# A change to a kernel

A Trainium2 kernel in raw Bass. Each change is traced through the code before it is run; then its result is given, and at the end why.

## The inputs

From the reference program:

~~~python
kernel_name = 'mk_perceiver_d2_seqx_r8_c7b535'
~~~

The reference program's inputs, by name, type and shape:

~~~text
x: float32 [64, 32, 256]
ctx_2048: float32 [64, 257, 256]
mask_1xSxS2_ff0: float32 [1, 32, 257]
L0_xattn_Wq: float32 [256, 2048]
L0_xattn_bq: float32 [2048]
L0_xattn_Wk: float32 [256, 512]
L0_xattn_bk: float32 [512]
L0_xattn_Wv: float32 [256, 512]
L0_xattn_bv: float32 [512]
L0_xattn_Wo: float32 [2048, 256]
L0_xattn_qn_w: float32 [128]
L0_xattn_kn_w: float32 [128]
L0_attn_Wq: float32 [256, 256]
L0_attn_k_weight: float32 [512, 256]
L0_attn_v_weight: float32 [512, 256]
L0_attn_Wg: float32 [256, 256]
L0_attn_Wout: float32 [256, 256]
L0_ffn_gate_w: float32 [8, 256]
L0_ffn_w1: float32 [8, 128, 256]
L0_ffn_w2: float32 [8, 256, 128]
L0_ffn_w3: float32 [8, 128, 256]
L0_ffn_ws1: float32 [128, 256]
L0_ffn_ws2: float32 [256, 128]
L0_ffn_ws3: float32 [128, 256]
L1_xattn_ln_w: float32 [256]
L1_xattn_ln_b: float32 [256]
L1_xattn_wq: float32 [2048, 256]
L1_xattn_wq_scale: float32 []
L1_xattn_q_in_scale: float32 [256]
L1_xattn_wqx: float32 [2048, 256]
L1_xattn_wqx_scale: float32 []
L1_xattn_qx_in_scale: float32 [256]
L1_xattn_wk: float32 [1024, 256]
L1_xattn_wk_scale: float32 []
L1_xattn_k_in_scale: float32 [256]
L1_xattn_wv: float32 [1024, 256]
L1_xattn_wv_scale: float32 []
L1_xattn_v_in_scale: float32 [256]
L1_xattn_w_kv_x: float32 [2048, 256]
L1_xattn_qln_w: float32 [128]
L1_xattn_qln_b: float32 [128]
L1_xattn_kln_w: float32 [128]
L1_xattn_kln_b: float32 [128]
L1_xattn_qxln_w: float32 [128]
L1_xattn_qxln_b: float32 [128]
L1_xattn_kxln_w: float32 [128]
L1_xattn_kxln_b: float32 [128]
L1_xattn_wproj: float32 [256, 4096]
L1_xattn_proj_w_scale: float32 []
L1_xattn_proj_in_scale: float32 []
L1_xattn_proj_smooth: float32 [4096]
L1_attn_wq: float32 [256, 256]
L1_attn_wk: float32 [256, 256]
L1_attn_wv: float32 [256, 256]
L1_attn_wo: float32 [256, 256]
L1_attn_lambda_q1: float32 [8]
L1_attn_lambda_k1: float32 [8]
L1_attn_lambda_q2: float32 [8]
L1_attn_lambda_k2: float32 [8]
L1_attn_subln_w: float32 [16]
L1_ffn_SU_ug: float32 [256]
L1_ffn_SU_dp: float32 [1024]
L1_ffn_Wscale_ug: float32 [2048]
L1_ffn_Wscale_dp: float32 [256]
L1_ffn_W_up: float32 [1024, 256]
L1_ffn_W_gate: float32 [1024, 256]
L1_ffn_W_down: float32 [256, 1024]
~~~

## The kernel

This version passes the check below. Parts that the changes do not touch are left out, as marked.

~~~python
import math
from contextlib import ExitStack
import concourse.bass as bass
from concourse import mybir
F32 = mybir.dt.float32
BF16 = mybir.dt.bfloat16
U16 = mybir.dt.uint16
U32 = mybir.dt.uint32
F32R = mybir.dt.float32r
I32 = mybir.dt.int32
ALU = mybir.AluOpType
ACT = mybir.ActivationFunctionType
# ... lines 13 to 16 left out
S = 32
SE = 257
BT = P // S
# ... lines 20 to 27 left out
class Part(ExitStack):
# ... lines 29 to 31 left out
    def semaphore(self, name):
# ... lines 33 to 43 left out
class Signal:
    def __init__(self, ctx, nc, name, per, unit=1):
        self.sem = ctx.semaphore(name)
        self.per, self.unit, self.name = per, unit, name
    def prime(self, eng):
        eng.sem_inc(self.sem, self.per * self.unit)
    def now(self, i, k):
        assert 1 <= k <= self.per, (self.name, k, self.per)
        return i * (self.per * self.unit) + (self.per + k) * self.unit
# ... lines 53 to 55 left out
    def after(self, i, k):
        return self.now(i, k) if k >= 1 else self.before(i, k + self.per)
# ... lines 58 to 64 left out
def cross_attention(nc, d, X, ident, layer, tiles, begin=None, after=None):
    L1 = layer == 1
    G = 8 if L1 else 4
# ... lines 68 to 79 left out
    with Part(nc) as ctx:
# ... lines 81 to 87 left out
        if L1:
            queries, yc = after
# ... lines 90 to 171 left out
        gate = ctx.semaphore(n + "gate")
# ... lines 173 to 192 left out
        k_done = sig("k_projected", BT * G)
        k_raw = sig("k_copied", BT * G)
        k_sq = sig("k_squared", BT * G)
# ... lines 196 to 244 left out
        def _(sp):
# ... lines 246 to 273 left out
                             ).then_inc(out_weights, 16)
            def load_context(i, b):
                sp.wait_ge(pc_copied.sem, pc_copied.before(i, HC * (b + 1)))
                sp.dma_start(cT[:, b, :, :], d["ctxT"][i * BT + b].rearrange("c p n -> p c n")
                             ).then_inc(ctx_in[b].sem, 16)
                sp.dma_start(cn[:, b, :, :], d["ctx"][i * BT + b][0:LAST, :].rearrange("(c p) n -> p c n", p=P)
                             ).then_inc(ctx_in[b].sem, 16)
            def send_last(i, b, nxt):
                if not nxt:
                    sp.wait_ge(last_back.sem, last_back.after(i, b - 1))
                sp.wait_ge(last_turned.sem, last_turned.now(i, b + 1))
                sp.dma_start(last_row[b % 2].rearrange("(v a q) -> a v q", v=UNITS, a=4),
                             last_rows[S - 1:P:S, :].rearrange("a (v q) -> a v q", v=UNITS)
                             ).then_inc(last_sent.sem, 16)
            def fetch_last(i, b, nxt):
                if not nxt:
                    sp.wait_ge(pc_copied.sem, pc_copied.after(i, HC * (b + 1 - NLAST)))
                sp.wait_ge(last_sent.sem, last_sent.now(i, b + 1))
                sp.dma_start(last[:, b % NLAST, :], last_row[b % 2].unsqueeze(0).to_broadcast([P, UNITS * P])
                             ).then_inc(last_back.sem, 16)
            def tile(i, first, nxt):
                if L1 and not first:
                    load_core_output(i - 1)
                for b in range(BT):
                    if L1 and first and b == 2:
                        load_out_weights(1)
                    send_last(i, b, nxt)
                    if b == 0 and not first:
                        load_context(i, BT - 1)
                    if b > 0 and nxt:
                        load_context(i + 1, b - 1)
                    fetch_last(i, b, nxt)
            load_context(0, 0)
            if not L1:
                sp.dma_start(X[:, 1:tiles, :], x_rows[:, 1:tiles, :]).then_inc(tokens_loaded, 16)
            sp.dma_start(wv[:], d["wv"].rearrange("(c p) n -> p c n", p=P)).then_inc(late_weights, 16)
            if L1:
                load_out_weights(0)
            else:
                sp.dma_start(wo[:], d["wo"].rearrange("(h p) n -> p h n", p=P)).then_inc(late_weights, 16)
            for b in range(1, BT):
                load_context(0, b)
            tile(0, True, True)
            with sp.Fori(1, tiles - 1) as i:
                tile(i, False, True)
            tile(tiles - 1, False, False)
            if L1:
                load_core_output(tiles - 1)
        NLOADS = 2 if L1 else 3
        @block.tensor
        def _(pe):
            for s in (xt_done, q_done, qt_done, k_done, ss_done, s_done, pt_done, pc_done, v_done, y_done):
                s.prime(pe)
            if not L1:
                pe.wait_ge(begin[2], 16 * 2)
            def transpose_tokens(t):
                pe.wait_ge(xn_done.sem, xn_done.now(t, 1))
                for c in range(HC):
                    m = pe.transpose(PC[1][:, c * P:(c + 1) * P], xn[:, c * P:(c + 1) * P], ident[:])
                m.then_inc(xt_done.sem, 1)
            def project_query(t, k):
                if k == 0:
                    x_ready = xq_done if L1 else xt_copied
                    pe.wait_ge(x_ready.sem, x_ready.now(t, 1))
                    pe.wait_ge(xt_copied.sem, xt_copied.now(t, 1))
                for c in range(HC):
                    if L1:
                        for j in range(2):
                            m = pe.matmul(QB[k][:, :], xnT[:, c, :], wq[j][:, c, k * 512:(k + 1) * 512],
                                          start=c == 0 and j == 0, stop=c == HC - 1 and j == 1)
                    else:
                        m = pe.matmul(QB[k][:, :], xnT[:, c, :], wq[:, c, k * 512:(k + 1) * 512],
                                      start=c == 0, stop=c == HC - 1)
                m.then_inc(q_done.sem, 1)
            def transpose_query(t, k):
                pe.wait_ge(qn_done.sem, qn_done.now(t, k + 1))
                for h in range(4):
                    m = pe.transpose(TB[k][:, h * P:(h + 1) * P], qn[:, 4 * k + h, :], ident[:])
                m.then_inc(qt_done.sem, 1)
            def project_key(t, b, g):
                j = b * G + g
# ... lines 355 to 360 stand in the diff
                m.then_inc(k_done.sem, 1)
            def sum_squares(t, b, y):
                pe.wait_ge(k_sq.sem, k_sq.now(t, b * G + 4 * (y + 1)))
                pe.wait_ge(k_log.sem, k_log.after(t, b * NG + y))
                for a in range(4):
                    m = pe.matmul(SSb[a * S:(a + 1) * S, 0:SE], ones[:], sq[:, (4 * y + a) % SQ, :], start=True, stop=True)
                m.then_inc(ss_done.sem, 1)
            def scores(t, b, v):
                y, j = v // J, v % J
                if v == 0:
                    pe.wait_ge(qT_ready.sem, qT_ready.now(t, b + 1))
                pe.wait_ge(k_raw.sem, k_raw.now(t, b * G + 4 * (y + 1)))
                pe.wait_ge(s_read.sem, s_read.after(t, UNITS * b + v - 1))
                for a in range(4):
                    g = 4 * y + a
                    m = pe.matmul(Sb[v % 2][a * S:(a + 1) * S, 0:KW], qT[:, b, J * g + j, :], kT[:, g, :],
                                  start=True, stop=True)
                m.then_inc(s_done.sem, 1)
            def transpose_probs(t, b, p):
                pe.wait_ge(pn_done.sem, pn_done.now(t, UNITS * b + 2 * p + 2))
                pe.wait_ge(pt_copied.sem, pt_copied.after(t, 2 * b + p))
                for v in range(2):
                    for c in range(KC):
                        at = v * KC + c
                        m = pe.transpose(PTb[:, at * P:(at + 1) * P], pr[:, 2 * p + v, c * P:(c + 1) * P], ident[:])
                m.then_inc(pt_done.sem, 1)
            def weigh_context(t, b):
                pe.wait_ge(pt_copied.sem, pt_copied.now(t, 2 * (b + 1)))
                pe.wait_ge(pc_copied.sem, pc_copied.after(t, HC * b))
                for h in range(HC):
                    for c in range(KC):
                        m = pe.matmul(PC[h][:, :], cn[:, b, c, h * P:(h + 1) * P], pT[:, c, :],
                                      start=c == 0, stop=c == KC - 1)
                    m.then_inc(pc_done.sem, 1)
            def project_values(t, b):
                pe.wait_ge(pc_copied.sem, pc_copied.now(t, HC * (b + 1)))
                for g in range(G):
                    for c in range(HC):
                        w = pcT[:, c, 0, :].rearrange("p (j a q) -> p a j q", j=J, a=4)[:, g]
                        m = pe.matmul(PC[0][:, g * P:(g + 1) * P].rearrange("p (j q) -> p j q", j=J),
                                      wv[:, c, g * HD:(g + 1) * HD], w, start=c == 0, stop=c == HC - 1)
                m.then_inc(v_done.sem, 1)
            def project_value_pair(t, p):
                pe.wait_ge(pc_copied.sem, pc_copied.now(t, HC * 2 * (p + 1)))
                for z in range(NG):
                    wide = PC[z][:, :].rearrange("p (b a j q) -> p a b j q", b=2, a=4, j=J)
                    for a in range(4):
                        g = 4 * z + a
                        for c in range(HC):
                            w = pcT[:, c, :, z * J * P:(z + 1) * J * P].rearrange("p b (j a q) -> p a b j q", j=J, a=4)
                            m = pe.matmul(wide[:, a], wv[:, c, g * HD:(g + 1) * HD], w[:, a],
                                          start=c == 0, stop=c == HC - 1)
                    m.then_inc(v_done.sem, 1)
            def project_out(t, hs):
                if hs[0] == 0:
                    pe.wait_ge(o_copied.sem, o_copied.now(t, BT))
                for h in hs:
                    if L1:
                        for j in range(2):
                            m = pe.matmul(PC[1][:, 0:H], oT[:, h, :], wo[j][:, h, :], start=h == 0 and j == 0,
                                          stop=h == NH - 1 and j == 1)
                    else:
                        m = pe.matmul(PC[1][:, 0:H], oT[:, h, :], wo[:, h, :], start=h == 0, stop=h == NH - 1)
                if hs[-1] == NH - 1:
                    m.then_inc(y_done.sem, 1)
            def first_piece(i, s, cur, prev, nxt):
                if s == 0 and nxt:
                    project_query(i + 1, 0)
                if s == LATE_SLOT and nxt:
                    if L1:
                        pe.wait_ge(q_in.sem, q_in.now(i + 1, 2))
                        if prev:
                            pe.wait_ge(v_read.sem, v_read.now(i - 1, 4))
                    project_query(i + 1, 2)
                if s == OUT_SLOT:
                    if L1 and cur:
                        pe.wait_ge(pc_copied.sem, pc_copied.now(i, HC))
                    if prev:
                        project_out(i - 1, range(0, NH // 2))
                    if nxt:
# ... lines 441 to 513 left out
                first_piece(i, s, cur, prev, nxt)
                if cur and L1 and s < 3:
                    project_key(i, s, 7)
                second_piece(i, s, cur, prev, nxt)
                if cur:
                    if L1:
                        sum_squares(i, s, 1)
                    scores(i, s, 2)
                    scores(i, s, 3)
                for t, b in back(i, s, 1, cur, prev):
                    banks_free(i, s, t, b, cur, prev, nxt)
                    weigh_context(t, b)
            def tile(i, cur, prev, nxt):
                for s in slots(cur):
                    slot(i, s, cur, prev, nxt)
                if L1 and not prev:
                    pe.wait_ge(out_split, 2)
            transpose_tokens(0)
            for k in range(4):
                if k >= 2:
                    pe.wait_ge(q_in.sem, q_in.now(0, k - 1))
                if L1:
                    pe.wait_ge(queries_split, k + 1)
                elif k == 0:
                    pe.wait_ge(query_weights, 16)
                project_query(0, k)
            for k in range(4):
                if k == 0:
                    pe.wait_ge(q_in.sem, q_in.now(0, 4))
                if k in (1, 3):
                    pe.wait_ge(qt_copied.sem, qt_copied.now(0, k // 2 + 1))
                transpose_query(0, k)
            pe.wait_ge(qt_copied.sem, qt_copied.now(0, 4))
            pe.wait_ge(ready, 1)
            pe.wait_ge(key_weights, 16)
            run(pe, tile)
        @block.scalar
        def _(act):
            if not L1:
                xt_copied.prime(act)
            for s in (q_sq, q_log, q_rs, qt_copied, k_sq, k_log, k_rs, e_done, pn_done, ln_log, ln_rs):
                s.prime(act)
            if not L1:
                k_raw.prime(act)
            act.preload_act_table_set(EXPLN)
            act.wait_ge(ready, 1)
            def rsqrt_tokens(t):
                act.wait_ge(ln_agg.sem, ln_agg.now(t, 1))
                act.activation(lr[:], mv[:, 1:2], ACT.Ln, bias=eps_ln[:], scale=1.0 + 1e-5 if L1 else 1.0
                               ).then_inc(ln_log.sem, 1)
                act.wait_ge(ln_log.sem, ln_log.now(t, 1))
                act.activation(lr[:], lr[:], ACT.Exp, scale=-0.5).then_inc(ln_rs.sem, 1)
            def copy_tokens(t):
                act.wait_ge(xt_done.sem, xt_done.now(t, 1))
                act.wait_ge(q_done.sem, q_done.before(t, 4))
                act.activation(xnT[:], PC[1][:, 0:H].rearrange("p (c t) -> p c t", c=HC), ACT.Copy
                               ).then_inc(xt_copied.sem, 1)
            def square_query(t, k):
                act.wait_ge(q_in.sem, q_in.now(t, k + 1))
                act.wait_ge(q_sum.sem, q_sum.after(t, k - 1))
                act.activation(qsq[:, k % 2, :, :], qn[:, 4 * k:4 * k + 4, :], ACT.Square).then_inc(q_sq.sem, 1)
            def rsqrt_query(t, k):
                hs = slice(8 * k, 8 * k + 8)
                act.wait_ge(q_sum.sem, q_sum.now(t, 2 * k + 2))
                act.activation(qr[:, hs], qss[:, hs], ACT.Ln, bias=eps_h[:], scale=1.0 / HD).then_inc(q_log.sem, 1)
                act.wait_ge(q_log.sem, q_log.now(t, k + 1))
                act.activation(qr[:, hs], qr[:, hs], ACT.Exp, scale=-0.5).then_inc(q_rs.sem, 1)
            def copy_query(t, k):
                act.wait_ge(qt_done.sem, qt_done.now(t, k + 1))
                act.wait_ge(qT_ready.sem, qT_ready.before(t, BT))
                src = TB[k][:, :].rearrange("p (h b q) -> p h b q", h=4, b=BT)
                dst = qTn[:, :, 4 * k:4 * k + 4, :].rearrange("p b h q -> p h b q")
                if L1:
                    act.activation(dst, src, ACT.Identity, scale=qscale[:], bias=qbias[:]).then_inc(qt_copied.sem, 1)
                else:
                    act.activation(dst, src, ACT.Copy, scale=qscale[:]).then_inc(qt_copied.sem, 1)
            def key(t, b, g):
                j = b * G + g
                if g < SQ:
                    act.wait_ge(ss_done.sem, ss_done.after(t, NG * (b - 1) + g // 4 + 1))
# ... lines 594 to 600 stand in the diff
                act.wait_ge(s_done.sem, s_done.after(t, UNITS * b))
                act.activation(kT[:, g, :], Kb[j % 2][:, 0:SE], ACT.Identity, bias=bkv[:, 0, g:g + 1]
                               ).then_inc(k_raw.sem, 1)
                act.activation(sq[:, g, :], Kb[j % 2][:, 0:SE], ACT.Square, bias=bkv[:, 0, g:g + 1]
                               ).then_inc(k_sq.sem, 1)
            def rsqrt_key(t, b, y):
                r = rs[:, y, :]
                act.wait_ge(ss_done.sem, ss_done.now(t, b * NG + y + 1))
                act.wait_ge(top_done.sem, top_done.after(t, UNITS * (b - 1) + J * (y + 1)))
                act.activation(r, SSb[:, 0:SE], ACT.Ln, bias=eps_h[:]).then_inc(k_log.sem, 1)
                act.wait_ge(k_log.sem, k_log.now(t, b * NG + y + 1))
                act.activation(r, r, ACT.Exp, scale=-0.5).then_inc(k_rs.sem, 1)
            def exp_scores(t, b, v):
                u = UNITS * b + v
                act.wait_ge(top_done.sem, top_done.now(t, u + 1))
                act.activation(pr[:, v, :], pr[:, v, :], ACT.Exp, bias=ntop[:, u:u + 1], scale=1.0 if L1 else -1.0,
                               accum_out=ps[:, u:u + 1]).then_inc(e_done.sem, 1)
            def norm_probs(t, b, v):
                u = UNITS * b + v
                act.wait_ge(r_done.sem, r_done.now(t, u + 1))
                act.activation(pr[:, v, :], pr[:, v, :], ACT.Copy, scale=rps[:, u:u + 1]).then_inc(pn_done.sem, 1)
            def first_piece(i, s, prev, nxt):
                if s == 0 and nxt:
                    square_query(i + 1, 0)
                if s == LATE_SLOT and nxt:
                    square_query(i + 1, 2)
                if s == OUT_SLOT and nxt:
                    copy_query(i + 1, 0)
            def second_piece(i, s, prev, nxt):
                if s == 0 and nxt:
                    square_query(i + 1, 1)
                if s == LATE_SLOT and nxt:
                    square_query(i + 1, 3)
                if s == OUT_SLOT and nxt:
                    copy_query(i + 1, 1)
                if s == 3 and nxt and L1:
                    copy_query(i + 1, 2)
                    copy_query(i + 1, 3)
            def split_out(z):
                act.wait_ge(out_weights, 16 * (z + 1))
                act.activation(wo[0][:, 8 * z:8 * z + 8, :], wo_raw[:], ACT.Copy).then_inc(out_upper, 1)
            def slot(i, s, cur, prev, nxt):
                for t, b in back(i, s, 1, cur, prev):
                    norm_probs(t, b, 3)
                for g in range(4):
                    if cur:
                        key(i, s, g)
                    if g == 1 and s == 0 and nxt and not L1:
                        copy_tokens(i + 1)
                if L1 and cur:
                    key(i, s, 4)
                if s == OUT_SLOT and nxt:
                    rsqrt_query(i + 1, 0)
                if s == 3 and nxt:
                    rsqrt_query(i + 1, 1)
                if cur:
                    rsqrt_key(i, s, 0)
                    if s == 3 and nxt and not L1:
                        copy_query(i + 1, 2)
                        copy_query(i + 1, 3)
                    exp_scores(i, s, 0)
                    if L1:
                        key(i, s, 5)
                    exp_scores(i, s, 1)
                    if L1:
                        key(i, s, 6)
                    norm_probs(i, s, 0)
                    norm_probs(i, s, 1)
                if cur and L1 and s == 3:
                    key(i, s, 7)
                first_piece(i, s, prev, nxt)
                if cur and L1 and s < 3:
                    key(i, s, 7)
                second_piece(i, s, prev, nxt)
                if cur:
                    if L1:
                        rsqrt_key(i, s, 1)
                    exp_scores(i, s, 2)
                    exp_scores(i, s, 3)
                    norm_probs(i, s, 2)
# ... lines 681 to 707 left out
        def _(pool):
            qT_ready.prime(pool)
            def queries_of_batch(t, b):
                pool.wait_ge(qt_copied.sem, qt_copied.now(t, 4))
                pool.wait_ge(s_done.sem, s_done.before(t, UNITS * (b + 1)))
                pool.sem_inc(gate, 1)
# ... lines 714 to 724 left out
        def _(dve):
# ... lines 726 to 728 left out
            if L1:
                for s in (k_raw, v_read, x_added, xt_copied):
                    s.prime(dve)
            dve.memset(ones[:], 1.0 / HD)
            dve.memset(eps_ln[:], 1e-10 if L1 else 1e-5)
            dve.memset(eps_h[:], EPS)
            dve.wait_ge(weights, 16 * NLOADS)
            step = [0]
            def then(ins):
                step[0] += 1
                ins.then_inc(setup, 1)
                dve.wait_ge(setup, step[0])
            if L1:
                then(dve.reciprocal(inv_in[:], vecs[:, 4:6]))
                then(dve.tensor_tensor(lnw[:], vecs[:, 0:2], inv_in[:], ALU.mult))
                then(dve.tensor_tensor(lnb[:], vecs[:, 2:4], inv_in[:], ALU.mult))
                then(dve.reciprocal(inv_sm[:], smooth[:]))
                then(dve.tensor_scalar(qscale[:], vecs[:, 6:7], SCALE, None, ALU.mult))
                then(dve.tensor_scalar(qbias[:], vecs[:, 7:8], SCALE, None, ALU.mult))
                then(dve.tensor_tensor(yscale[:], vecs[:, 11:12], vecs[:, 12:13], ALU.mult))
            else:
                then(dve.scalar_tensor_tensor(qscale[:], nw[:, 0:1], SCALE, nw[:, 1:2], ALU.mult, ALU.mult))
                then(dve.tensor_scalar(mask[:], mask[:], -1.0, None, ALU.mult))
                dve.wait_ge(begin[2], 16 * 2)
            dve.sem_inc(ready, 1)
            def split_queries(k):
                at = slice(k * 512, (k + 1) * 512)
                dve.wait_ge(queries_upper, k + 1)
                for c in range(HC):
                    w = dve.tensor_tensor(wq[1][:, c, at], raw_queries[c][:, at], wq[0][:, c, at], ALU.subtract)
                w.then_inc(queries_split, 1)
            def split_out(z):
                dve.wait_ge(out_upper, z + 1)
                dve.tensor_tensor(wo[1][:, 8 * z:8 * z + 8, :], wo_raw[:], wo[0][:, 8 * z:8 * z + 8, :], ALU.subtract
                                  ).then_inc(out_split, 1)
            def token_stats(t):
                dve.bn_stats(stats[:], X[:, t, :]).then_inc(ln_sum.sem, 1)
                dve.wait_ge(ln_sum.sem, ln_sum.now(t, 1))
                dve.sem_inc(gate, 1)
                dve.bn_aggr(mv[:], stats[:]).then_inc(ln_agg.sem, 1)
            def norm_tokens(t):
                dve.wait_ge(ln_rs.sem, ln_rs.now(t, 1))
                dve.wait_ge(xt_done.sem, xt_done.before(t, 1))
                dve.tensor_scalar(xn[:], X[:, t, :], mv[:, 0:1], lr[:], ALU.subtract, ALU.mult
                                  ).then_inc(xn_done.sem, 1)
            def quantise_tokens(t):
                dve.wait_ge(xt_done.sem, xt_done.now(t, 1))
                for c in range(HC):
                    w = dve.tensor_scalar(xb[:, c * P:(c + 1) * P], PC[1][:, c * P:(c + 1) * P], lnw[:, c:c + 1],
                                          lnb[:, c:c + 1], ALU.mult, ALU.add)
                w.then_inc(xt_copied.sem, 1)
                dve.wait_ge(xt_copied.sem, xt_copied.now(t, 1))
                dve.tensor_scalar(xb[:], xb[:], FP8_MAX, -FP8_MAX, ALU.min, ALU.max).then_inc(xq_steps.sem, 1)
            def round_tokens(t):
                dve.wait_ge(xq_steps.sem, xq_steps.now(t, 1))
                dve.tensor_scalar(xe[:].bitcast(U16), xb[:].bitcast(U16), 0x7F80, None, ALU.bitwise_and
                                  ).then_inc(xq_steps.sem, 1)
                dve.wait_ge(xq_steps.sem, xq_steps.now(t, 2))
                dve.tensor_scalar(xe[:], xe[:], FP8_SMALLEST, FP8_ROUND_BF16, ALU.max, ALU.mult
                                  ).then_inc(xq_steps.sem, 1)
                dve.wait_ge(xq_steps.sem, xq_steps.now(t, 3))
                dve.tensor_tensor(xb[:], xb[:], xe[:], ALU.add).then_inc(xq_steps.sem, 1)
                dve.wait_ge(xq_steps.sem, xq_steps.now(t, 4))
                dve.wait_ge(q_done.sem, q_done.before(t, 4))
                dve.tensor_tensor(xnT[:].rearrange("p c t -> p (c t)"), xb[:], xe[:], ALU.subtract
                                  ).then_inc(xq_done.sem, 1)
            def copy_queries(t, k):
                dst = qn[:, 4 * k:4 * k + 4, :].rearrange("p h e -> p (h e)")
                dve.wait_ge(q_done.sem, q_done.now(t, k + 1))
                dve.wait_ge(qt_done.sem, qt_done.before(t, k + 1))
                if L1:
                    dve.tensor_copy(dst, QB[k][:, :]).then_inc(q_in.sem, 1)
                else:
                    dve.tensor_tensor(dst, QB[k][:, :], bq[:, k * 512:(k + 1) * 512], ALU.add).then_inc(q_in.sem, 1)
            def sum_queries(t, k):
                dve.wait_ge(q_sq.sem, q_sq.now(t, k + 1))
                dve.tensor_reduce(qss[:, 4 * k:4 * k + 4], qsq[:, k % 2, :, :], AX.X, ALU.add).then_inc(q_sum.sem, 1)
            def norm_queries(t, k):
                q = qn[:, 4 * k:4 * k + 4, :]
                dve.wait_ge(q_rs.sem, q_rs.now(t, k // 2 + 1))
                dve.tensor_tensor(q, q, qr[:, 4 * k:4 * k + 4].unsqueeze(2).to_broadcast([P, 4, HD]), ALU.mult
                                  ).then_inc(qn_done.sem, 1)
            def copy_key(t, b, g):
                j = b * G + g
                dve.wait_ge(k_done.sem, k_done.now(t, j + 1))
                dve.wait_ge(s_done.sem, s_done.after(t, UNITS * (b - 1) + J * (g // 4 + 1)))
                dve.tensor_scalar(kT[:, g, 0:SE], Kb[j % 2][:, 0:SE], vecs[:, 8:9], None, ALU.mult
                                  ).then_inc(k_raw.sem, 1)
            def shift_scores(t, b, v):
                u, y, B = UNITS * b + v, v // J, Sb[v % 2]
                dve.wait_ge(s_done.sem, s_done.now(t, u + 1))
                dve.wait_ge(k_rs.sem, k_rs.now(t, b * NG + y + 1))
                dve.wait_ge(pt_done.sem, pt_done.after(t, 2 * (b - 1) + v // 2 + 1))
                if v == 0:
                    dve.wait_ge(last_turned.sem, last_turned.after(t, b))
                if L1:
                    dve.sem_inc(gate, 1)
                    dve.tensor_tensor_reduce(pr[:, v, :], B[:, 0:SE], rs[:, y, :], 1.0, -3.0e38, ALU.mult, ALU.max,
                                             top[:, u:u + 1]).then_inc(s_read.sem, 1)
                    dve.wait_ge(s_read.sem, s_read.now(t, u + 1))
                    qkb = B[:, SE:KW]
                    dve.tensor_scalar(ntop[:, u:u + 1], qkb, top[:, u:u + 1], qkb, ALU.subtract, ALU.subtract
                                      ).then_inc(top_done.sem, 1)
                else:
                    dve.scalar_tensor_tensor(pr[:, v, :], B[:, 0:SE], -1.0, rs[:, y, :], ALU.mult, ALU.mult
                                             ).then_inc(s_read.sem, 1)
                    dve.wait_ge(s_read.sem, s_read.now(t, u + 1))
                    dve.sem_inc(gate, 1)
                    dve.tensor_tensor_reduce(pr[:, v, :], pr[:, v, :], mask[:], 1.0, 3.0e38, ALU.add, ALU.min,
                                             ntop[:, u:u + 1]).then_inc(top_done.sem, 1)
            def invert_sum(t, b, v):
                u = UNITS * b + v
                dve.wait_ge(e_done.sem, e_done.now(t, u + 1))
                dve.reciprocal(rps[:, u:u + 1], ps[:, u:u + 1]).then_inc(r_done.sem, 1)
            def copy_probs(t, b, p):
                dve.wait_ge(pt_done.sem, pt_done.now(t, 2 * b + p + 1))
                if p == 0:
                    dve.wait_ge(pc_done.sem, pc_done.after(t, HC * b))
                    dve.wait_ge(pc_copied.sem, pc_copied.after(t, HC * b))
                dve.tensor_copy(pT[:, :, 2 * p * P:2 * (p + 1) * P].rearrange("k c (v r) -> k v c r", v=2),
                                PTb[:, :].rearrange("k (v c r) -> k v c r", v=2, c=KC)).then_inc(pt_copied.sem, 1)
            def turn_last(t, b):
                dve.wait_ge(pn_done.sem, pn_done.now(t, UNITS * (b + 1)))
                dve.wait_ge(last_sent.sem, last_sent.after(t, b))
                dve.transpose(last_rows[:], pr[:, :, SE - S:SE]).then_inc(last_turned.sem, 1)
            def copy_weighed(t, b, h):
                if h == 0:
                    dve.wait_ge(last_back.sem, last_back.now(t, b + 1))
                    dve.wait_ge(v_done.sem, v_done.after(t, b // 2 * 2 if L1 else b))
                dve.wait_ge(pc_done.sem, pc_done.now(t, HC * b + h + 1))
                dve.scalar_tensor_tensor(pcT[:, h, b % NPC, :], last[:, b % NLAST, :], cT[:, b, h, LAST:SE], PC[h][:, :],
                                         ALU.mult, ALU.add).then_inc(pc_copied.sem, 1)
            def copy_heads(t, b):
                dve.wait_ge(v_done.sem, v_done.now(t, b + 1))
                if b == 0:
                    dve.wait_ge(y_done.sem, y_done.before(t, 1))
                src = PC[0][:, :].rearrange("p (g j q) -> p g j q", g=G, j=J)
                dst = oT[:, :, b * S:(b + 1) * S].rearrange("p (g j) q -> p g j q", g=G)
                bias = bkv[:, 1, :].unsqueeze(2).unsqueeze(3).to_broadcast([P, G, J, S])
                dve.tensor_tensor(dst, src, bias, ALU.add).then_inc(o_copied.sem, 1)
            def scale_heads(t, p, queries):
                if p == 0:
                    dve.wait_ge(o_copied.sem, o_copied.before(t, 4))
                else:
                    dve.wait_ge(o_copied.sem, o_copied.now(t, 2))
                wide = lambda x, z: x[:, z * 512:(z + 1) * 512].rearrange("p (b h q) -> p b h q", b=2, q=S)
                for z in range(2):
                    if queries:
                        norm_queries(t + 1, 2 + z)
                    dve.wait_ge(v_done.sem, v_done.now(t, 2 * p + z + 1))
                    inv = inv_sm[:, 8 * z:8 * z + 8].unsqueeze(1).unsqueeze(3).to_broadcast([P, 2, 8, S])
                    src = PC[z][:, :].rearrange("p (b h q) -> p b h q", b=2, q=S)
                    dve.tensor_tensor(wide(qb, z), src, inv, ALU.mult).then_inc(v_read.sem, 1)
                dve.wait_ge(v_read.sem, v_read.now(t, 2 * p + 2))
                dve.tensor_scalar(qb[:], qb[:], FP8_MAX, -FP8_MAX, ALU.min, ALU.max).then_inc(oq_steps.sem, 1)
            def exponents_of_heads(t, p):
                dve.wait_ge(oq_steps.sem, oq_steps.now(t, 4 * p + 1))
                dve.tensor_scalar(qe[:].bitcast(U16), qb[:].bitcast(U16), 0x7F80, None, ALU.bitwise_and
                                  ).then_inc(oq_steps.sem, 1)
            def steps_of_heads(t, p):
                dve.wait_ge(oq_steps.sem, oq_steps.now(t, 4 * p + 2))
                dve.tensor_scalar(qe[:], qe[:], FP8_SMALLEST, FP8_ROUND_BF16, ALU.max, ALU.mult
                                  ).then_inc(oq_steps.sem, 1)
            def round_heads(t, p):
                dve.wait_ge(oq_steps.sem, oq_steps.now(t, 4 * p + 3))
                dve.tensor_tensor(qb[:], qb[:], qe[:], ALU.add).then_inc(oq_steps.sem, 1)
            def store_heads(t, p):
                dve.wait_ge(oq_steps.sem, oq_steps.now(t, 4 * p + 4))
# ... lines 897 to 1037 left out
class TokenNorm:
    def __init__(self, ctx, nc, n, X, ident, pt=PT):
# ... lines 1040 to 1048 left out
        self.gate = ctx.semaphore(n + "ln_gate")
# ... lines 1050 to 1068 left out
    def vector_moments(self, dve, i):
# ... lines 1070 to 1073 left out
        dve.sem_inc(self.gate, 1)
# ... lines 1075 to 1112 left out
        sem = lambda name: ctx.semaphore("x1_" + name)
# ... lines 1114 to 1432 left out
        sem = lambda name: ctx.semaphore("c1_" + name)
# ... lines 1434 to 1564 left out
def experts(nc, d, X, ident, tiles, core):
# ... lines 1566 to 1570 left out
    with Part(nc) as ctx:
# ... lines 1572 to 1623 left out
        def _(pe):
            for s in (ln.turned, r_done, h_done, y_done):
                s.prime(pe)
            with pe.Fori(0, passes) as i:
# ... lines 1628 to 1636 left out
                for e in range(ALL + 1):
                    if e < ALL:
                        pe.wait_ge(g_done.sem, g_done.after(i, e - 1))
# ... lines 1640 to 1644 left out
                    if e:
                        f = e - 1
                        pe.wait_ge(g_done.sem, g_done.now(i, e))
                        pe.wait_ge(x_added.sem, x_added.after(i, f - 1))
# ... lines 1649 to 1657 left out
        def _(act):
# ... lines 1659 to 1661 left out
            def one_pass(i, nxt):
# ... lines 1663 to 1666 left out
                for e in range(ALL):
                    act.wait_ge(h_done.sem, h_done.now(i, 2 * e + 1))
                    act.wait_ge(g_done.sem, g_done.after(i, e - 1))
# ... lines 1670 to 1677 left out
        def _(dve):
# ... lines 1679 to 1696 left out
            def one_pass(i, nxt):
# ... lines 1698 to 1708 left out
                dve.sem_inc(ln.gate, 1)
# ... lines 1710 to 1712 left out
                dve.sem_inc(ln.gate, 1)
# ... lines 1714 to 1722 left out
                for e in range(ALL + 1):
                    if e < ALL:
                        dve.wait_ge(h_silu.sem, h_silu.now(i, e + 1))
                        dve.wait_ge(h_done.sem, h_done.now(i, 2 * e + 2))
                        dve.wait_ge(y_done.sem, y_done.after(i, e - 1))
# ... lines 1728 to 1742 left out
def core_attention(nc, core, X, yc, ident, tiles):
    n = "c1_"
    G = 8
# ... lines 1746 to 1748 left out
    with Part(nc) as ctx:
# ... lines 1750 to 1811 left out
        gate = ctx.semaphore(n + "gate")
# ... lines 1813 to 1834 left out
        def _(pe):
# ... lines 1836 to 1842 left out
            def project(t, k):
# ... lines 1844 to 1849 left out
                else:
                    pe.wait_ge(ev_done.sem, ev_done.after(t, k - 2))
# ... lines 1852 to 1998 left out
        def _(dve):
# ... lines 2000 to 2004 left out
            dve.sem_inc(ready, 1)
            def token_stats(t):
                dve.bn_stats(stats[:], X[:, t, :]).then_inc(ln_sum.sem, 1)
                dve.wait_ge(ln_sum.sem, ln_sum.now(t, 1))
                dve.sem_inc(gate, 1)
# ... lines 2010 to 2121 left out
def difference_attention(nc, d, X, ident, tiles, ahead):
# ... lines 2123 to 2130 left out
    with Part(nc) as ctx:
# ... lines 2132 to 2161 left out
        SB = ctx.enter_context(nc.psum_tensor(n + "S", [P, 4, 512], F32))
# ... lines 2163 to 2171 left out
        gate = ctx.semaphore(n + "gate")
# ... lines 2173 to 2218 left out
        def _(pe):
# ... lines 2220 to 2238 left out
            def scores(t):
                pe.wait_ge(k_copied.sem, k_copied.now(t, 1))
                pe.sem_inc(gate, 1)
# ... lines 2242 to 2248 left out
            def weigh_values(t):
                pe.wait_ge(v_copied.sem, v_copied.now(t, 1))
                pe.wait_ge(dT_done.sem, dT_done.now(t, 1))
                pe.sem_inc(gate, 1)
# ... lines 2253 to 2347 left out
        def _(dve):
# ... lines 2349 to 2354 left out
            def token_moments(t):
                dve.wait_ge(ln.summed.sem, ln.summed.now(t, 1))
                dve.sem_inc(gate, 1)
                dve.bn_aggr(ln.mv[:, 0, :], ln.stats[:, 0, :]).then_inc(ln.aggregated.sem, 1)
            def norm_tokens(t):
                dve.wait_ge(x_turned.sem, x_turned.before(t, 1))
                dve.sem_inc(gate, 1)
# ... lines 2362 to 2468 left out
def hadamard_ffn(nc, ahead, X, ident, tiles, out_rows):
# ... lines 2470 to 2476 left out
    with Part(nc) as ctx:
# ... lines 2478 to 2523 left out
        def _(pe):
# ... lines 2525 to 2540 left out
            def one_pass(i, nxt, first=False):
                pe.wait_ge(ln.copied.sem, ln.copied.now(i, HC))
                for k in range(FC):
                    if first and k < 2:
                        pe.wait_ge(up_folded, 3 + k)
                    pe.wait_ge(g_done.sem, g_done.after(i, k - 1))
# ... lines 2547 to 2579 left out
        def _(act):
# ... lines 2581 to 2596 left out
            def one_pass(i, nxt, first=False):
                for k in range(FC):
                    act.wait_ge(h_done.sem, h_done.now(i, 2 * k + 1))
                    act.wait_ge(g_done.sem, g_done.after(i, k - 1))
# ... lines 2601 to 2688 left out
def build(nc, d, out, n_batches):
    tiles = n_batches // BT
    with ExitStack() as ctx:
# ... lines 2692 to 2705 left out
        cross_attention(nc, sub(d, "x1_"), X, ident, 1, tiles, after=(queries, yc))
# ... lines 2707 to 2783 left out
~~~

## The check

Each version is built for the chip and then run in the instruction-level simulator with its race detector on. The run must end, and the outputs must be finite and agree with the reference within bounds. A version can fail by a data race, a semaphore race, a deadlock, NaN or inf, wrong values, a read of memory that it has not written, or a refusal by the build. The simulator fills memory that was never written with NaN and refuses most reads of bytes that still belong to an earlier tile. The race detector takes semaphore waits and drains, with what follows from them, as order. Queue order serves between TensorE's matmuls and transposes, except in the row-tile case below; on another engine it does not order a compute instruction's write after an earlier compute instruction's read, whatever the distance. It also counts as data races, when nothing orders them, two engines on one PSUM bank and 32-partition quadrant, reads included; two matmuls from different row tiles of one tiling mode into one bank and quadrant; and two Pool instructions in which different Q7 cores both read or both write the same 16 partitions, the cores being counted from each operand's start partition. A wait on an engine's compute instruction covers its earlier compute instructions. Most reads of SBUF or PSUM bytes last written under another tensor's name are refused, padding included.

## Change 1, to the kernel above

~~~diff
--- before.py
+++ after.py
@@ -355,6 +355,9 @@
                 if g == 0:
                     pe.wait_ge(ctx_in[b].sem, ctx_in[b].now(t, 1))
                 pe.wait_ge(k_sq.sem, k_sq.after(t, j - 1))
+                if L1:
+                    pe.sem_inc(gate, 1)
+                    pe.wait_ge(k_raw.sem, k_raw.after(t, j - 1))
                 for c in range(HC):
                     m = pe.matmul(Kb[j % 2][:, 0:SE], wk[:, c, g * HD:(g + 1) * HD], cT[:, b, c, :],
                                   start=c == 0, stop=c == HC - 1)
@@ -594,7 +597,7 @@
                 else:
                     act.wait_ge(ss_done.sem, ss_done.now(t, NG * b + 1))
                 if L1:
-                    act.wait_ge(k_raw.sem, k_raw.now(t, j + 1))
+                    act.wait_ge(k_done.sem, k_done.now(t, j + 1))
                     act.activation(sq[:, g % SQ, :], Kb[j % 2][:, 0:SE], ACT.Square).then_inc(k_sq.sem, 1)
                     return
                 act.wait_ge(k_done.sem, k_done.now(t, j + 1))
~~~

### Trace

1. The diff, in order.
   - Hunk 1, `project_key` on TensorE, L1 only: adds `pe.sem_inc(gate, 1)` and `pe.wait_ge(k_raw.sem, k_raw.after(t, j - 1))` before the matmuls into `Kb[j % 2]`.
   - Hunk 2, `key` on ScalarE, L1 only: the wait before the Square of `Kb[j % 2]` changes from `k_raw.now(t, j + 1)` to `k_done.now(t, j + 1)`. The operands `sq[:, g % SQ, :]` and `Kb[j % 2][:, 0:SE]` are unchanged.

2. Who touches the semaphores. In L1 `k_raw` is primed by DVE (`for s in (k_raw, v_read, x_added, xt_copied)`) and incremented by DVE in `copy_key`; ACT increments it only on the non-L1 path, after the `return`. `k_done` is primed and incremented by TensorE. With BT = 4 (128 partitions over S = 32) and G = 8, `per` is 32. In tile 0, `k_raw.after(0, j - 1)` is a wait for 32 + (j - 1) when j is 2 or more. For j = 1 or 0 it goes to the `before` branch, whose body is left out; by its use elsewhere it refers to the previous tile's counts, which the prime stands for in tile 0.

3. Can the new TensorE wait hang? For j = 5 it needs the DVE copies of keys 0 to 3. Before the change `pe.wait_ge(k_sq.sem, k_sq.after(t, j - 1))` already needed the squares of keys 0 to 3, and each square waited for its own `k_raw`. The same DVE copies were thus required at the same place, so no new cycle arises. At j = 31 the argument is identical with 30 keys.

4. Is the write side of `Kb` protected? Key j overwrites the buffer of key j-2. The matmul now waits for the square of j-2 through `k_sq` and for the copy of j-2 through `k_raw`. Both readers are covered, so the write after read closes.

5. Does `pe.sem_inc(gate, 1)` meet a wait? Printed uses of this part's `gate` are bare increments, on Pool in `queries_of_batch` and on DVE in `shift_scores`. No printed line waits on it. Some lines of the part are left out; nothing printed makes this a semaphore race.

6. Now the read side. For key j, DVE executes
   `dve.wait_ge(k_done.sem, k_done.now(t, j + 1))`, a wait on `s_done`, then `dve.tensor_scalar(kT[:, g, 0:SE], Kb[j % 2][:, 0:SE], ...)`.
   ACT executes its `ss_done` wait, `act.wait_ge(k_done.sem, k_done.now(t, j + 1))`, then the Square of the same `Kb[j % 2][:, 0:SE]`. Both read the same PSUM bytes on all four quadrants. The Trainium skill's PSUM page states that ScalarE-read with VectorE-read on one bank and quadrant raises `PSUM_COLLISION`, and the check counts reads.

7. Could ACT's square still come after DVE's copy by another path? Take tile 0, b = 0, key 1. ACT's sequence is key 0, key 1 in `for g in range(4)`, with `copy_tokens` excluded for L1. Key 1 waits on `ss_done.after` (a sum over the previous batch when g is below SQ) and on `k_done` = 32 + 2 = 34. `k_done` for key 1 comes from matmuls whose new `k_raw` wait names at most the copies through key j-2, so never the copy of key 1 itself, which cannot begin before that same `k_done`. If g were not below SQ, the wait would be for this batch's first sum, but four keys must be squared before that sum, so SQ is at least 4 and this branch does not apply to key 1. No edge from copy 1 to square 1 exists.

8. Could DVE's copy be after ACT's square instead? `copy_key` waits only on `k_done` and `s_done`, and `s_done` for b = 0 concerns the previous tile. The DVE queue order around `copy_key` is left out, but in the passing kernel ACT's square j waited for copy j; DVE therefore could not have required square j, or anything later on ACT, before copy j without deadlock. That path is shut as well.

9. A middle key, b = 2, g = 2, j = 18: both engines are released by `k_done` = 32 + 19 = 51, with TensorE's `k_raw` wait reaching only 17 copies. The same pair is unordered. The last batch, j = 26, is alike: 59 releases both.

10. Weighing. The semaphore arithmetic and the buffer reuse hold. The removed `k_raw` wait was the only printed order between DVE's read and ACT's read of one `Kb` bank, and the TensorE wait orders only the next write to it. The forecast is a PSUM bank conflict between ScalarE and VectorE, reported as a data race at the early keys of the first tile of layer 1.

Verdict before the run: it fails with a data race (chance of passing: 3 in 100).

### Result

The version failed with a data race.

~~~text
PsumBankConflict: PSUM bank conflict (core 0): DVE READ(x1_Kb0) and the earlier Activation READ(x1_Kb0) both use PSUM bank 0, partitions 0-31, and nothing orders them: the earlier instruction is Activation instruction #2416 and engine DVE is only synchronized with Activation instructions through #2413.
Prior Instruction I-11408 : ACT Activation wait:S[x1_k_projected]>=33 out=[dt.float32@x1_sq_set:[[1285, 128], [1, 257]]] in=[dt.float32@x1_Kb0_set:[[512, 128], [1, 257]], 0, 1, 0] func=ActivationFunctionType.Square  update:S[x1_k_squared]++1
Current Instruction I-12698 : DVE TensorScalarPtr wait:S[x1_scores_done]>=14 out=[dt.float32@x1_kT_set:[[2064, 128], [1, 257]]] in=[dt.float32@x1_Kb0_set:[[512, 128], [1, 257]], dt.float32@x1_vecs_set+8:[[24, 128], [1, 1]]] op0=AluOpType.mult reverse0=False op1=AluOpType.bypass reverse1=False apply_transpose=False is_tensor_scalar_addr=False is_scalar_tensor_tensor=False is_tensor_tensor_scan=False negate_second_output=False  update:S[x1_k_copied]++1
~~~

## Why change 1 failed

Another version passed the same check. Against the failing version:

~~~diff
--- before.py
+++ after.py
@@ -354,10 +354,8 @@
                 j = b * G + g
                 if g == 0:
                     pe.wait_ge(ctx_in[b].sem, ctx_in[b].now(t, 1))
-                pe.wait_ge(k_sq.sem, k_sq.after(t, j - 1))
-                if L1:
-                    pe.sem_inc(gate, 1)
-                    pe.wait_ge(k_raw.sem, k_raw.after(t, j - 1))
+                last_reader = k_raw if L1 else k_sq
+                pe.wait_ge(last_reader.sem, last_reader.after(t, j - 1))
                 for c in range(HC):
                     m = pe.matmul(Kb[j % 2][:, 0:SE], wk[:, c, g * HD:(g + 1) * HD], cT[:, b, c, :],
                                   start=c == 0, stop=c == HC - 1)
@@ -813,7 +811,7 @@
                                   ).then_inc(qn_done.sem, 1)
             def copy_key(t, b, g):
                 j = b * G + g
-                dve.wait_ge(k_done.sem, k_done.now(t, j + 1))
+                dve.wait_ge(k_sq.sem, k_sq.now(t, j + 1))
                 dve.wait_ge(s_done.sem, s_done.after(t, UNITS * (b - 1) + J * (g // 4 + 1)))
                 dve.tensor_scalar(kT[:, g, 0:SE], Kb[j % 2][:, 0:SE], vecs[:, 8:9], None, ALU.mult
                                   ).then_inc(k_raw.sem, 1)
~~~

In layer 1 key 0 lies in `Kb[0]`, and two engines read it. ACT now runs `act.wait_ge(k_done.sem, k_done.now(t, j + 1))`, which for t = 0, j = 0 is 32 + 1 = 33, the `wait:S[x1_k_projected]>=33` printed for I-11408. `copy_key` on DVE waits for that same 33, then for `s_done`; its printed 14 fits key 0 or key 2. Key 2's matmul waits for the square of key 0, so the unordered copy is key 0's. Before the change, `act.wait_ge(k_raw.sem, k_raw.now(t, j + 1))` put the square after the copy. The new `k_raw` wait on TensorE orders only the next write to the bank.

The deciding rule, in the check and the message, is that two engines on one PSUM bank and quadrant need an order, reads included. The repair's `dve.wait_ge(k_sq.sem, k_sq.now(t, j + 1))` puts the copy after the square: a cure, with the order reversed.

A chip would be harmed too where the reads overlap: the Trainium skill's PSUM page measures ScalarE-read with VectorE-read on one bank and quadrant as `PSUM_COLLISION`, mostly with wrong data. This kernel on a chip: not run.

The trace in hindsight. The forecast was right. Step 6 decided it by naming the two readers and their common `k_done` wait; steps 7 and 8 ruled out an order in either direction.

Step 5 is incomplete where it says "on Pool in `queries_of_batch` and on DVE in `shift_scores`": `token_stats` also runs `dve.sem_inc(gate, 1)`. Its finding on `gate` rests partly on left-out lines. The 34 of step 7, and the 51, 17 and 59 of step 9, recount correctly.

Step 7 traced key 1; the report is on key 0, at 33. Its bound that SQ is at least 4 holds: the row of 1285 for `x1_sq_set` gives 1285 / 257 = 5 slots.

To carry over. When a wait that put one engine's read of a PSUM bank after another engine's read is swapped for a wait on the producer, check that some other wait still orders the two reads. A wait added at the bank's next writer does not.
